# A change to a kernel

A Trainium2 kernel in raw Bass. Each change is traced through the code before it is run; then its result is given, and at the end why.

## The inputs

From the reference program:

~~~python
kernel_name = 'mk_recurrent_d1_jaxref_r4_57a778'
~~~

The reference program's inputs, by name, type and shape:

~~~text
L0_attn_x: float32 [16, 512, 256]
L0_attn_ln0_w: float32 [256]
L0_attn_ln0_b: float32 [256]
L0_attn_ln1_w: float32 [256]
L0_attn_ln1_b: float32 [256]
L0_attn_ln2_w: float32 [256]
L0_attn_ln2_b: float32 [256]
L0_attn_time_decay: float32 [256]
L0_attn_time_first: float32 [256]
L0_attn_tmk: float32 [256]
L0_attn_tmv: float32 [256]
L0_attn_tmr: float32 [256]
L0_attn_Wk: float32 [256, 256]
L0_attn_Wv: float32 [256, 256]
L0_attn_Wr: float32 [256, 256]
L0_attn_Wo: float32 [256, 256]
L0_attn_cmk: float32 [256]
L0_attn_cmr: float32 [256]
L0_attn_Wfk: float32 [1024, 256]
L0_attn_Wfr: float32 [256, 256]
L0_attn_Wfv: float32 [256, 1024]
L0_ffn_Wg: float32 [256, 8]
L0_ffn_W1: float32 [8, 256, 512]
L0_ffn_W2: float32 [8, 512, 256]
~~~

## The kernel

This version passes the check below. Parts that the changes do not touch are left out, as marked.

~~~python
from contextlib import ExitStack
import concourse.bass as bass
from concourse import mybir
F32 = mybir.dt.float32
I32 = mybir.dt.int32
F32R = mybir.dt.float32r
ALU = mybir.AluOpType
ACT = mybir.ActivationFunctionType
AX_X = mybir.AxisListType.X
ds = bass.ds
P = 128
ROUTER_ROUNDS = 3
BIT_ROUND = 4
SELECT_ROUND = BIT_ROUND + 7
LIST_ROUND = SELECT_ROUND + 1
# ... lines 16 to 32 left out
def rwkv_times_moe(nc, x, xT, vec, ln0_w, ln0_b, WkT, WvT, WrT, WoT, WfkT, WfrT, WfvT, Wg, W1, W2,
                   consts, tile_iota, token_ids, pad_rows, sorted_list, xs_rows, out):
    T, C = x.shape
    SEQ = 512
    NB = T // SEQ
    CH = C // P
    J = SEQ // P
# ... lines 40 to 48 left out
    LT = NTILE // (NB - LIST_ROUND)
    assert CH == 2 and J == 4 and E * NCH == P and NT >= NTILE + E - 1 and NT % RING == 0
    assert NB == 4 * (ROUTER_ROUNDS + 1) and BIT_ROUND == ROUTER_ROUNDS + 1 and NTILE % LT == 0
    with ExitStack() as ctx:
# ... lines 53 to 61 left out
        w0_bc = sb("w0_bc", [P, C])
        b0_bc = sb("b0_bc", [P, C])
# ... lines 64 to 105 left out
        hn = part(J * C).rearrange("p (j c) -> p j c", j=J)
        moe_end = at[0]
        x_in = part(J * C).rearrange("p (j c) -> p j c", j=J)
# ... lines 109 to 162 left out
        var_ready pow_ready bit_step bit_counted bit_summed route_step route_pe route_exp_in route_exp_out
        probs_turned routed pads_out list_cur list_scattered list_in w1_in w2_in
        x_in x_out s_out fetched x0_ready scaled0 embedded moments_step ln1_stats cf1_ready hn1_ready tr1_done
        h1_ready mix1_step mix1_done mixr_scaled mixr1_done proj_done kvr_ready wkv_step pre_done relu2_done exp_done att_done o_done
        x2_done ln2_step ln2_stats cf2_ready hn2_ready tr2_done h2_ready mix2_step mixk_done mixk_hi wfk_hi_done mix2_done mixr2_done
        kf_done relu_done sq_done fr_done sigf_done kv_done s_done s_mult rstd1_step rstd2_step
        rows_zeroed idx_ready s_idx_ready info_ready xn_done turned mlp_in_ready h_done gelu_done y_done tanh_done
        combine_step combined""".split()
        names += [f"{n}{i}" for n in ("gathered", "s_gathered") for i in range(RING)] + [f"rows_out{i}" for i in range(RING)]
        S = {n: sem(n) for n in names}
        def tile_row(b):
            return s_ring[:, ds((b & 3) * (J * C), J * C)]
        def wait_run(eng, s, value):
            eng.wait_ge(s, value)
            if not isinstance(value, int):
                eng.sem_inc(S["waited"])
        xT_k = xT.rearrange("(k p) t -> p k t", p=P)
        xrows = x.rearrange("(n p) c -> p n c", p=P)
        xs_store = xs_rows.rearrange("(n p) c -> p n c", p=P)
        y_ps = [psM[:, 2, 0:C], psR[:, 0:C]]
        def steps(eng, step):
            for t in range(-3, RING):
                step(t, t % RING, t // RING)
            with eng.Fori(1, NT // RING - 1) as g:
                for i in range(RING):
                    step(RING * g + i, i, g)
            for t in range(NT - RING, NT):
                step(t, t % RING, t // RING)
        block = ctx.enter_context(nc.Block())
        @block.sync
        def _(sp):
            def load_tokens(n):
                if n >= 2:
                    sp.wait_ge(S["a_stats"], n - 1)
                sp.dma_start(xa[n % 2], xrows[:, n * J:(n + 1) * J, :]).then_inc(S[f"xa_in{n % 2}"], 16)
            def load_channels(n):
                if n >= 2:
                    sp.wait_ge(S["logits_done"], n - 1)
                sp.dma_start(xta[n % 2], xT_k[:, :, n * SEQ:(n + 1) * SEQ]).then_inc(S[f"xta_in{n % 2}"], 16)
            def load_weights(ready, *pairs):
                for w_sb, w_dram in pairs:
                    sp.dma_start(w_sb, w_dram.rearrange("(k p) n -> p k n", p=P)).then_inc(S[ready], 16)
            load_tokens(0)
            sp.dma_start(x_in, xrows[:, 0:J, :]).then_inc(S["x_in"], 16)
            load_tokens(1)
            sp.dma_start(cst[:], consts[:, 0:5 * P].rearrange("p (i q) -> p i q", i=5)).then_inc(S["ident_in"], 16)
            sp.dma_start(wg_sb.rearrange("p (k e) -> p k e", k=CH),
                         Wg.rearrange("(k p) e -> p k e", p=P)).then_inc(S["wg_in"], 16)
            sp.dma_start(vecs[:], vec.rearrange("(c p) n -> p c n", p=P)).then_inc(S["params_in"], 16)
            sp.dma_start(w0_bc[:], ln0_w.partition_broadcast(P)).then_inc(S["params_in"], 16)
            sp.dma_start(b0_bc[:], ln0_b.partition_broadcast(P)).then_inc(S["params_in"], 16)
            load_channels(0)
            load_channels(1)
            load_weights("proj_w_in", (wk, WkT), (wv, WvT), (wr, WrT))
            for n in (2, 3):
                load_tokens(n)
                load_channels(n)
            load_weights("weights_in", (wo, WoT), (wfv, WfvT), (wfk, WfkT), (wfr, WfrT))
            sp.dma_start(erev, consts[:, 5 * P:5 * P + E]).then_inc(S["consts_in"], 16)
            sp.dma_start(iota_sb[0:1, :], tile_iota).then_inc(S["consts_in"], 16)
            sp.dma_start(ids_sb, token_ids).then_inc(S["consts_in"], 16)
            sp.dma_start(sorted_list, pad_rows).then_inc(S["pads_out"], 16)
            def load_x(b):
                sp.dma_start(x_in, xrows[:, ds(b * J, J), :]).then_inc(S["x_in"], 16)
                store_x(b)
            def store_x(b):
# ... lines 229 to 236 stand in the diff
                             tile_row(b).rearrange("p (j c) -> p j c", j=J)).then_inc(S["s_out"], 16)
            store_x(0)
            x_free(1)
            load_x(1)
            for n in (4, 5):
# ... lines 242 to 255 stand in the diff
                store_s(b - 3)
            sp.wait_ge(S["routed"], 1)
            for e in range(E):
                sp.dma_start(w2_sb.rearrange("p (e k f) -> p e k f", e=E, k=FK)[:, e],
                             W2[e].rearrange("(k p) f -> p k f", p=P)).then_inc(S["w2_in"], 16)
            store_s(NB - 3)
            sp.wait_ge(S["list_scattered"], 16 * NTILE)
            sp.dma_start(list_sb[:].rearrange("p n w -> p (n w)"),
                         sorted_list.rearrange("(p n) w -> p (n w)", p=P)).then_inc(S["list_in"], 16)
            sp.wait_ge(S["mix2_done"], NB)
            sp.wait_ge(S["mixr2_done"], NB)
            for e in range(E):
                sp.dma_start(w1_sb.rearrange("p (e k f) -> p e k f", e=E, k=CH)[:, e],
                             W1[e].rearrange("(k p) f -> p k f", p=P)).then_inc(S["w1_in"], 16)
            store_s(NB - 2)
            store_s(NB - 1)
        @block.gpsimd
        def _(pool):
            pool.memset(minus_half[:], -0.5).then_inc(S["pool_const"], 1)
            pool.wait_ge(S["pool_const"], 1)
            mv = mvA.rearrange("p (n s) -> p n s", s=2)
            sv = small.rearrange("p (k n) -> p k n", n=NTILE)
            def norm_scales(g, first, last):
                st = Steps(pool, S["pow_ready"], 8, g, S["waited"])
                n = slice(first * J, (last + 1) * J)
                mean, var, half = mv[:, n, 0], mv[:, n, 1], minus_half[:, n]
                scale0, offset0, r, offset = stats0[:, n, 0], stats0[:, n, 1], info[:, n, 2], info[:, n, 3]
                pool.wait_ge(S["a_step"], 2 * last + 2)
                st.then(pool.tensor_scalar(sv[:, 0, n], var, EPS, 1.0, ALU.add, ALU.mult))
                st.wait()
                st.then(pool.tensor_tensor(r, sv[:, 0, n], half, ALU.pow))
                st.wait()
                pool.tensor_tensor(sv[:, 1, n], var, r, ALU.mult)
                st.then(pool.tensor_scalar(sv[:, 2, n], mean, -1.0, 0.0, ALU.mult, ALU.add))
                st.wait()
                st.then(pool.tensor_tensor(sv[:, 3, n], sv[:, 1, n], r, ALU.mult))
                st.wait()
                st.then(pool.tensor_scalar(sv[:, 4, n], sv[:, 3, n], EPS, 1.0, ALU.add, ALU.mult))
                st.wait()
                st.then(pool.tensor_tensor(sv[:, 5, n], sv[:, 4, n], half, ALU.pow))
                st.wait()
                st.then(pool.tensor_tensor(scale0, sv[:, 5, n], r, ALU.mult))
                st.wait()
                pool.tensor_tensor(offset0, sv[:, 2, n], scale0, ALU.mult)
                st.then(pool.tensor_tensor(offset, sv[:, 2, n], r, ALU.mult))
                st.end()
            def add_to_list(b, half):
                wait_run(pool, S["list_cur"], b - (LIST_ROUND - 1))
                if isinstance(b, int) and b == LIST_ROUND:
                    pool.wait_ge(S["pads_out"], 16)
                for j in range(half * LT // 2, (half + 1) * LT // 2):
                    pool.indirect_dma_start(sorted_list[:, :], bass.IndirectOffsetOnAxis(place_cur[:, j:j + 1], axis=0),
                                            info_cur[:, j, :], None).then_inc(S["list_scattered"], 16)
            def rstd(b, stats, mv, lnw, cf, step, ready):
                st = Steps(pool, S[step], 2, b, S["waited"])
                wait_run(pool, S[stats], b + 1)
                pool.tensor_scalar(lnw[:, 0], mv[:, :, 1], EPS, 1.0, ALU.add, ALU.mult)
                st.then(pool.tensor_scalar(lnw[:, 1], mv[:, :, 0], -1.0, 0.0, ALU.mult, ALU.add))
                st.wait()
                st.then(pool.tensor_tensor(cf[:, 0], lnw[:, 0], minus_half[:, 0:J], ALU.pow))
                st.wait()
                pool.tensor_tensor(cf[:, 1], lnw[:, 1], cf[:, 0], ALU.mult).then_inc(S[ready], 1)
                st.end()
            def embed(b):
                wait_run(pool, S["x0_ready"], b + 1)
# ... lines 321 to 329 stand in the diff
                for c in range(CH):
                    ins = pool.tensor_scalar(dst[:, c], dmix[:, c], vecs[:, c, V[m]:V[m] + 1], 0.0, ALU.mult, ALU.add)
                ins.then_inc(S["mixr_scaled"], 1)
                wait_run(pool, S["mixr_scaled"], scaled)
                pool.tensor_tensor(dst, dst, hT[:, :, 0:SEQ], ALU.add).then_inc(S[done], 1)
            def mix_r1(b):
                mix_r(b, "mix1_step", mixA[:, 2], "tmr", "mixr1_done", 2 * b if not isinstance(b, int) or b else 1)
            def mix_r2(b):
                mix_r(b, "mix2_step", mixB_r, "cmr", "mixr2_done", 2 * b + (2 if isinstance(b, int) and b == NB - 1 else 3))
            def residual2(b):
                wait_run(pool, S["s_mult"], b + 1)
                xs = tile_row(b)
                pool.tensor_tensor(xs, xs, sigf, ALU.add).then_inc(S["s_done"], 1)
            def rstd1(b):
                rstd(b, "ln1_stats", mv1, lnw1, cf1, "rstd1_step", "cf1_ready")
            def rstd2(b):
                rstd(b, "ln2_stats", mv2, lnw2, cf2, "rstd2_step", "cf2_ready")
            def round_(b, ffn=True, listing=False, ahead=True):
                if ahead:
                    embed(b + 1)
                if listing:
                    add_to_list(b, 0)
                if ahead:
                    rstd1(b + 1)
                if listing:
                    add_to_list(b, 1)
                if ahead:
                    mix_r1(b + 1)
                rstd2(b)
                if ffn:
                    residual2(b - 1)
                mix_r2(b)
            norm_scales(0, 0, 0)
            embed(0)
            rstd1(0)
            norm_scales(1, 1, 3)
            mix_r1(0)
            for b in range(ROUTER_ROUNDS):
                round_(b, b > 0)
                norm_scales(b + 2, 4 * b + 4, 4 * b + 7)
            with pool.Fori(ROUTER_ROUNDS, LIST_ROUND) as b:
                round_(b)
            round_(LIST_ROUND, listing=True)
            with pool.Fori(LIST_ROUND + 1, NB - 1) as b:
                round_(b, listing=True)
            round_(NB - 1, listing=True, ahead=False)
            def gather(t, i, columns=slice(0, 2 * C), source=xs_rows[:, :]):
                wait_run(pool, S["idx_ready"], t + 1)
                pool.indirect_dma_start(rows[i][:, columns], None, source,
                                        bass.IndirectOffsetOnAxis(row_idx[i][:, 0:1], axis=0),
                                        bounds_check=T - 1, oob_is_err=False).then_inc(S[f"gathered{i}"], 16)
            def gather_s(t):
                pool.wait_ge(S["s_idx_ready"], 1)
                pool.indirect_dma_start(rows[t][:, C:2 * C], None, xs_rows.rearrange("t (h c) -> (t h) c", h=2),
                                        bass.IndirectOffsetOnAxis(s_idx[:, t:t + 1], axis=0),
                                        bounds_check=2 * T - 1, oob_is_err=False).then_inc(S[f"s_gathered{t}"], 16)
            def scatter(t, i):
                wait_run(pool, S["combined"], t + 1)
                pool.indirect_dma_start(out[:, :], bass.IndirectOffsetOnAxis(out_idx[i][:, 0:1], axis=0),
                                        out_t[i], None, bounds_check=T - 1, oob_is_err=False
                                        ).then_inc(S[f"rows_out{i}"], 16)
            pool.wait_ge(S["mix2_done"], NB)
            pool.wait_ge(S["mixr2_done"], NB)
            for i in range(RING):
                ins = pool.memset(rows[i], 0.0)
            ins.then_inc(S["rows_zeroed"], 1)
            pool.wait_ge(S["rows_zeroed"], 1)
            for t in range(RING):
                gather(t, t, slice(0, C), x[:, :])
            residual2(NB - 1)
            pool.wait_ge(S["x_out"], 16 * NB)
            pool.wait_ge(S["s_out"], 16 * NB)
            for t in range(RING):
                gather_s(t)
            with pool.Fori(0, NT // RING - 1) as g:
                for i in range(RING):
                    scatter(RING * g + i, i)
                    gather(RING * g + (RING + i), i)
            for i in range(RING):
                scatter(NT - RING + i, i)
            for i in range(RING):
                pool.wait_ge(S[f"rows_out{i}"], 16 * (NT // RING))
        @block.scalar
        def _(act):
            act.wait_ge(S["params_in"], 48)
# ... lines 415 to 425 stand in the diff
                wait_run(act, S[cf_ready], b + 1)
                xs = tile_row(b)
                for j in range(J):
                    ins = act.activation(hn[:, j], xs[:, j * C:(j + 1) * C], ACT.Identity,
                                         scale=cf[:, 0, j:j + 1], bias=cf[:, 1, j:j + 1])
                ins.then_inc(S[ready], 1)
            def affine(b, tr_done, w, bias, ready):
                wait_run(act, S[tr_done], b + 1)
                for c in range(CH):
                    act.activation(hT[:, c, 1:SEQ + 1], psT[:, c, :], ACT.Identity,
# ... lines 436 to 441 stand in the diff
                    wait_run(act, S["mixr2_done"], b - 1)
                affine(b, "tr1_done", "ln1_w", "ln1_b", "h1_ready")
            def norm2(b):
                if not (isinstance(b, int) and b == NB - 1):
                    wait_run(act, S["tr1_done"], b + 2)
                norm(b, cf2, "cf2_ready", "hn2_ready")
            def affine2(b):
                if not (isinstance(b, int) and b == NB - 1):
                    wait_run(act, S["mix1_done"], 2 * b + 4)
                    wait_run(act, S["mixr1_done"], b + 2)
                affine(b, "tr2_done", "ln2_w", "ln2_b", "h2_ready")
            def take_kvr(b, lo, hi):
                if lo == 0 and not (isinstance(b, int) and b == 0):
                    wait_run(act, S["att_done"], 2 * b)
                for u in range(lo, hi):
                    act.wait_ge(S["proj_done"], b * (3 * CH) + (u + 1))
                    dst, src = kvs[:, u // CH, u % CH, :], psM[:, u % 3, :]
                    if u // CH == 2:
                        act.activation(dst, src, ACT.Tanh, scale=0.5).then_inc(S["kvr_ready"], 1)
                    else:
                        act.activation(dst, src, ACT.Copy).then_inc(S["kvr_ready"], 1)
            def exps(b, c):
                wait_run(act, S["pre_done"], b * CH + (c + 1))
                act.activation(E2[c][:, 0], qb[c], ACT.Relu, bias=wneg[:, c:c + 1])
                act.activation(E2[c][:, 1], qb[c], ACT.Relu, bias=uneg[:, c:c + 1]).then_inc(S["relu2_done"], 1)
                act.activation(E1[c], E1[c], ACT.Exp).then_inc(S["exp_done"], 1)
                wait_run(act, S["relu2_done"], b * CH + (c + 1))
                act.activation(E2[c], E2[c], ACT.Exp, scale=-1.0).then_inc(S["exp_done"], 1)
            def split_mix(b, c):
                wait_run(act, S["mixk_done"], CH * b + (c + 1))
                act.activation(mix_hi[:, c], kx[:, c], ACT.Copy).then_inc(S["mixk_hi"], 1)
            def relu(b, h):
                if h == 0:
                    wait_run(act, S["tr2_done"], b + 1)
                act.wait_ge(S["kf_done"], b * HC + (h + 1))
                act.activation(kf2[:, h], psM[:, h % 3, :], ACT.Relu).then_inc(S["relu_done"], 1)
            def square(b, h):
                act.wait_ge(S["relu_done"], b * HC + (h + 1))
                act.activation(kf2[:, h], kf2[:, h], ACT.Square).then_inc(S["sq_done"], 1)
            def sigmoid_fr(b):
                if not (isinstance(b, int) and b == 0):
                    wait_run(act, S["s_done"], b)
                for u in range(2):
                    act.wait_ge(S["fr_done"], 2 * b + (u + 1))
                    act.activation(sigf[:, u * 512:(u + 1) * 512], psM[:, (HC + u) % 3, :],
                                   ACT.Tanh, scale=0.5).then_inc(S["sigf_done"], 1)
            def relus(b, lo, hi):
                for h in range(lo, hi):
# ... lines 490 to 499 stand in the diff
                    exps(b, 1)
                if softmax:
                    act.wait_ge(S["route_exp_in"], 1)
                    act.activation(probs, logits, ACT.Exp).then_inc(S["route_exp_out"], 1)
                if ffn:
                    relus(b - 1, 3, HC)
                    square(b - 1, HC - 1)
                if ahead:
                    norm1(b + 1)
                if ffn:
# ... lines 510 to 515 stand in the diff
                    take_kvr(b + 1, 2, 4)
                affine2(b)
                for c in range(CH):
                    if ahead:
                        take_kvr(b + 1, 4 + c, 5 + c)
                    split_mix(b, c)
            norm0(0)
            norm1(0)
            act.wait_ge(S["weights_in"], 16 * 4)
            act.activation(wfk_hi[:], wfk, ACT.Copy).then_inc(S["wfk_hi_done"], 1)
            affine1(0)
            take_kvr(0, 0, 2)
            exps(0, 0)
            take_kvr(0, 2, 4)
# ... lines 530 to 542 stand in the diff
            def xn(t, i, g):
                act.wait_ge(S[f"gathered{i}"], g * 16 + 16)
                wait_run(act, S["info_ready"], t + 1)
                if not (isinstance(t, int) and t < 2):
                    wait_run(act, S["turned"], t - 1)
                nf = info_t[i]
                act.activation(xn_t[i % 2], rows[i][:, 0:C], ACT.Identity, scale=nf[:, 2:3], bias=nf[:, 3:4]
                               ).then_inc(S["xn_done"], 1)
            def gelu(t, i):
                if not (isinstance(t, int) and t < 2):
                    wait_run(act, S["y_done"], t - 1)
                act.wait_ge(S["h_done"], t + 1)
                act.activation(hT_t[i % 2].rearrange("p f t -> p (f t)"), psM[:, i % 2, :], ACT.Gelu
                               ).then_inc(S["gelu_done"], 1)
            def tanh(t, i):
                if not (isinstance(t, int) and t < 2):
                    wait_run(act, S["combined"], t - 1)
                wait_run(act, S["y_done"], t + 1)
                act.activation(th_t[i % 2], y_ps[i % 2], ACT.Tanh, scale=info_t[i][:, 1:2]
                               ).then_inc(S["tanh_done"], 1)
            def step(t, i, g):
                if not isinstance(t, int) or -3 <= t < NT - 3:
                    xn(t + 3, (i + 3) % RING, g + (i + 3) // RING)
                if not isinstance(t, int) or -1 <= t < NT - 1:
                    gelu(t + 1, (i + 1) % RING)
                if not isinstance(t, int) or t >= 0:
                    tanh(t, i)
            steps(act, step)
        @block.tensor
        def _(pe):
            def router_weights():
                pe.wait_ge(S["wg_in"], 16)
                for k in range(CH):
                    ins = pe.matmul(psR[:, 0:E], ones, wg_sb[:, k * E:(k + 1) * E], start=(k == 0), stop=(k == CH - 1))
                ins.then_inc(S["wg_mean"], 1)
                pe.wait_ge(S["wg_ready"], 1)
            def router(n, q, g):
                pe.wait_ge(S[f"xta_in{q % 2}"], g * 16 + 16)
                if not (isinstance(n, int) and n < 4):
                    wait_run(pe, S["logits_kept"], n - 3)
                for j in range(J):
                    for k in range(CH):
                        ins = pe.matmul(psR[:, (q * J + j) * E:(q * J + j + 1) * E], xta[q % 2][:, k, j * P:(j + 1) * P],
                                        wgc[:, k * E:(k + 1) * E], start=(k == 0), stop=(k == CH - 1))
                ins.then_inc(S["logits_done"], 1)
            def router_point(b, point):
                router(b * 4 + (4 + point), point, b * 2 + (2 + point // 2))
            def sum_bit(b, point):
                pe.wait_ge(S["bit_counted"], (b - BIT_ROUND) * 4 + (point + 3))
                pe.matmul(psR[:, 0:1], esum, tiny[:, 4:5], start=True, stop=True).then_inc(S["bit_summed"], 1)
            def softmax(b, point):
                if point == 1:
                    pe.wait_ge(S["route_step"], R_PEXP)
                    for j in range(J):
                        ins = pe.transpose(psR[:, j * P:(j + 1) * P], pexp[:, j * P:(j + 1) * P], ident)
                    ins.then_inc(S["probs_turned"], 1)
                elif point >= 2:
                    sum_bit(b, point)
            def route(b, point):
                pe.wait_ge(S["route_step"], (R_COUNTS, R_SEL, R_ONEHOT, R_KEPT)[point])
# ... lines 603 to 614 left out
            def turn(b, ready, done):
                wait_run(pe, S[ready], b + 1)
                for c in range(CH):
                    for j in range(J):
                        ins = pe.transpose(psT[:, c, j * P:(j + 1) * P], hn[:, j, c * P:(c + 1) * P], ident)
# ... lines 620 to 624 left out
            def turn2(b):
                wait_run(pe, S["h1_ready"], CH * b + 2 * CH) if not (isinstance(b, int) and b == NB - 1) else None
                turn(b, "hn2_ready", "tr2_done")
# ... lines 628 to 659 left out
            def hidden(b, extra, rnd):
                wait_run(pe, S["mixk_hi"], CH * b + CH)
                for h in range(HC):
# ... lines 663 to 682 left out
                    if h == 5:
                        extra(rnd, 0)
# ... lines 685 to 702 left out
            def round_(b, extra, ffn=True, ahead=True):
                if ffn:
                    hidden(b - 1, extra, b)
                    receptance(b - 1)
                    extra(b, 1)
                    channel_out(b - 1, 0)
                    channel_out(b - 1, 1)
                else:
                    extra(b, 0)
                    extra(b, 1)
                if ahead:
                    turn1(b + 1)
                if ffn:
                    channel_out(b - 1, 2)
                project_out(b)
                if ffn:
                    channel_out(b - 1, 3)
                if ahead:
                    project(b + 1, 0)
                extra(b, 2)
                if ahead:
                    project(b + 1, 1)
                turn2(b)
                if ahead:
                    project(b + 1, 2)
                extra(b, 3)
# ... lines 729 to 736 left out
            round_(0, router_point, ffn=False)
            with pe.Fori(1, ROUTER_ROUNDS) as b:
                round_(b, router_point)
            round_(ROUTER_ROUNDS, softmax)
            with pe.Fori(BIT_ROUND, SELECT_ROUND) as b:
                round_(b, sum_bit)
            round_(SELECT_ROUND, route)
            with pe.Fori(LIST_ROUND, NB - 1) as b:
                round_(b, nothing)
            round_(NB - 1, nothing, ahead=False)
# ... lines 747 to 788 left out
        def _(v):
# ... lines 790 to 837 left out
            def scores():
# ... lines 839 to 846 left out
                v.wait_ge(S["pow_ready"], 8 * (ROUTER_ROUNDS + 2))
# ... lines 848 to 868 left out
            def try_bit(b, point):
                bits = 2 + point
                st = Steps(v, S["bit_step"], 3 * 4, b - BIT_ROUND, S["waited"])
                st.k = 3 * bits
                if isinstance(b, int) and b == ROUTER_ROUNDS and point == 2:
                    st.then(v.memset(t_f, 0.0))
                    st.then(v.memset(bit.bitcast(I32), 1 << 29))
                else:
                    wait_run(v, S["bit_summed"], (b - BIT_ROUND) * 4 + bits)
# ... lines 878 to 885 left out
            def softmax(b, point):
# ... lines 887 to 998 left out
            def list_part(b):
                n = b - LIST_ROUND
                if not (isinstance(b, int) and b == LIST_ROUND):
# ... lines 1002 to 1006 left out
            def listing(b, point):
                if point == 0:
                    list_part(b)
            def fetch(b):
                if not (isinstance(b, int) and b == 0):
                    wait_run(v, S["x0_ready"], b)
                v.tensor_copy(stats_cur[:].rearrange("p j s -> p (j s)"),
                              stats0[:].rearrange("p t s -> p (t s)")[:, ds(b * (2 * J), 2 * J)]
                              ).then_inc(S["fetched"], 1)
            def moments(b, mv, st, ready):
                xs = tile_row(b)
# ... lines 1018 to 1024 left out
            def moments1(b):
                st = Steps(v, S["moments_step"], 1, b, S["waited"])
                wait_run(v, S["embedded"], b + 1)
# ... lines 1028 to 1030 left out
                st = Steps(v, S[step], 1, b, S["waited"])
                for c in range(CH):
                    v.wait_ge(S[ready], CH * b + (c + 1))
                    ins = v.tensor_tensor(dmix[:, c], hT[:, c, 1:SEQ + 1], hT[:, c, 0:SEQ], ALU.subtract)
                st.then(ins)
                st.wait()
                for dst, m in outs:
                    for c in range(CH):
                        ins = v.scalar_tensor_tensor(dst[:, c], dmix[:, c], vecs[:, c, V[m]:V[m] + 1],
                                                     hT[:, c, 0:SEQ], ALU.mult, ALU.add)
                        if done == "mixk_done":
                            ins.then_inc(S[done], 1)
                    if done != "mixk_done":
                        ins.then_inc(S[done], 1)
                st.end()
            def mix1(b):
                if not (isinstance(b, int) and b < 2):
                    wait_run(v, S["mix2_done"], b - 1)
                    wait_run(v, S["mixr2_done"], b - 1)
                mix(b, "h1_ready", "mix1_step", [(mixA[:, 0], "tmk"), (mixA[:, 1], "tmv")], "mix1_done")
            def mix2(b):
                if not (isinstance(b, int) and b == NB - 1):
                    wait_run(v, S["mix1_done"], 2 * b + 4)
                    wait_run(v, S["mixr1_done"], b + 2)
                mix(b, "h2_ready", "mix2_step", [(kx, "cmk")], "mixk_done")
                for c in range(CH):
                    v.wait_ge(S["mixk_hi"], CH * b + (c + 1))
                    ins = v.tensor_tensor(mix_lo[:, c], kx[:, c], mix_hi[:, c].bitcast(F32), ALU.subtract)
                ins.then_inc(S["mix2_done"], 1)
            def wkv_before(b, c, st):
                k = kvs[:, 0, c, :]
                v.wait_ge(S["kvr_ready"], b * (3 * CH) + (c + 1))
                st.then(v.tensor_tensor_scan(pp[:, 1:SEQ + 1], wneg[:, c:c + 1].to_broadcast([P, SEQ]), k, -1e38,
                                             ALU.add, ALU.max))
                st.wait()
                st.then(v.tensor_tensor(qb[c], pp[:, 0:SEQ], k, ALU.subtract))
                st.wait()
                w, u = wneg[:, c:c + 1], uneg[:, c:c + 1]
                v.tensor_scalar(E1[c][:, 0], qb[c], w, 0.0, ALU.add, ALU.min)
                v.tensor_scalar(E1[c][:, 1], qb[c], u, 0.0, ALU.add, ALU.min).then_inc(S["pre_done"], 1)
            def wkv_after(b, c, st):
                e1, f1, e2, f2 = E1[c][:, 0], E1[c][:, 1], E2[c][:, 0], E2[c][:, 1]
                val = kvs[:, 1, c, :]
                v.wait_ge(S["exp_done"], b * (2 * CH) + (2 * c + 2))
                v.wait_ge(S["kvr_ready"], b * (3 * CH) + (CH + c + 1))
                v.tensor_tensor_scan(bb[:, 1:SEQ + 1], e1, e2, 0.0, ALU.mult, ALU.add)
                st.then(v.tensor_tensor(evb, e2, val, ALU.mult))
                st.wait()
                v.tensor_tensor_scan(aa[:, 1:SEQ + 1], e1, evb, 0.0, ALU.mult, ALU.add)
                v.tensor_tensor(t1b, f2, val, ALU.mult)
                st.then(v.tensor_tensor(qb[c], f1, bb[:, 0:SEQ], ALU.mult))
                st.wait()
                v.tensor_tensor(e1, f1, aa[:, 0:SEQ], ALU.mult)
                st.then(v.tensor_tensor(qb[c], qb[c], f2, ALU.add))
                st.wait()
                v.reciprocal(e2, qb[c])
                st.then(v.tensor_tensor(e1, e1, t1b, ALU.add))
                st.wait()
                st.then(v.tensor_tensor(e1, e1, e2, ALU.mult))
                st.wait()
                v.wait_ge(S["kvr_ready"], b * (3 * CH) + (2 * CH + c + 1))
                v.scalar_tensor_tensor(att[:, c], kvs[:, 2, c, :], 1.0, e1, ALU.add, ALU.mult
                                       ).then_inc(S["att_done"], 1)
            def wkv(b, extra, ahead):
                st = Steps(v, S["wkv_step"], 14, b, S["waited"])
                for c in range(CH):
                    wkv_before(b, c, st)
                for c in range(CH):
                    if c == 0 and not (isinstance(b, int) and b == 0):
                        wait_run(v, S["o_done"], b)
                    extra(b, c)
                    if c == 1 and ahead:
                        moments1(b + 1)
                    wkv_after(b, c, st)
                st.end()
            def residual1(b):
                st = Steps(v, S["ln2_step"], 1, b, S["waited"])
                v.wait_ge(S["o_done"], b + 1)
                xs = tile_row(b)
                v.tensor_tensor(xs, xs, psM[:, 1:3, :].rearrange("p b n -> p (b n)"), ALU.add).then_inc(S["x2_done"], 1)
                wait_run(v, S["x2_done"], b + 1)
                moments(b, mv2, st, "ln2_stats")
                st.end()
            def residual2(b):
                v.wait_ge(S["kv_done"], J * b + J)
# ... lines 1116 to 1124 stand in the diff
                residual1(b)
                extra(b, 2)
                if ffn:
                    residual2(b - 1)
                extra(b, 3)
                mix2(b)
            statistics(0, 0, 0)
            router_weights()
            v.wait_ge(S["pow_ready"], 8)
            fetch(0)
            statistics(1, 1, 0)
            statistics(2, 0, 1)
            moments1(0)
            statistics(3, 1, 1)
# ... lines 1139 to 1156 stand in the diff
                v.tensor_copy(row_idx[i][:], index_of(t)).then_inc(S["idx_ready"], 1)
            def take_info(t, i):
                src = list_sb[:, t, :] if isinstance(t, int) else list_sb[:, ds(t, 1), :].rearrange("p n w -> p (n w)")
                v.tensor_copy(info_t[i][:], src.bitcast(F32)).then_inc(S["info_ready"], 1)
            def mlp_input(t, i):
                src = expert_at[0:1, t:t + 1] if isinstance(t, int) else expert_at[0:1, ds(t, 1)]
                w = v.value_load(src, min_val=0, max_val=(E - 1) * CH * F)
                if not (isinstance(t, int) and t < 2):
                    wait_run(v, S["h_done"], t - 1)
                v.tensor_copy(w1_t[i % 2].rearrange("p k f -> p (k f)"), w1_sb[:, ds(w, CH * F)])
                v.wait_ge(S["turned"], t + 1)
                v.tensor_copy(xnT[i % 2].rearrange("p k t -> p (k t)"), psT[:, i % 2, 0:C]
                              ).then_inc(S["mlp_in_ready"], 1)
            def combine(t, i, g):
                st = Steps(v, S["combine_step"], 2, t, S["waited"])
                th = th_t[i % 2]
                wait_run(v, S["tanh_done"], t + 1)
                if isinstance(t, int) and t < RING:
                    v.wait_ge(S[f"s_gathered{i}"], 16)
                v.tensor_copy(out_idx[i][:], index_of(t))
                st.then(v.scalar_tensor_tensor(out_t[i], y_ps[i % 2], info_t[i][:, 1:2],
                                               rows[i][:, C:2 * C], ALU.mult, ALU.mult))
                st.wait()
                st.then(v.scalar_tensor_tensor(th, th, 1.0, out_t[i], ALU.add, ALU.mult))
                st.wait()
                v.tensor_tensor(out_t[i], th, rows[i][:, 0:C], ALU.add).then_inc(S["combined"], 1)
                st.end()
            def step(t, i, g):
                if not isinstance(t, int) or t < NT - 3:
                    mlp_input(t + 3, (i + 3) % RING)
                if not isinstance(t, int) or t >= 0:
                    if not (isinstance(t, int) and t < RING):
                        wait_run(v, S[f"rows_out{i}"], g * 16)
                    combine(t, i, g)
                    if not isinstance(t, int) or t < NT - RING:
                        take_index(t + RING, i)
                if not isinstance(t, int) or t < NT - 4:
                    take_info(t + 4, (i + 4) % RING)
            v.wait_ge(S["list_in"], 16)
            for t in range(RING):
                take_index(t, t)
            take_info(0, 0)
            v.tensor_scalar(s_idx[:], list_sb[:, 0:RING, 0], 2.0, 1.0, ALU.mult, ALU.add).then_inc(S["s_idx_ready"], 1)
            residual2(NB - 1)
            v.wait_ge(S["w1_in"], 16 * E)
            steps(v, step)
def kernel(**inputs):
    import numpy as np
    import concourse.bacc as bacc
    from concourse.bass_utils import run_bass_kernel_spmd
    a = {k: np.asarray(v) for k, v in inputs.items()}
    x = np.ascontiguousarray(a["L0_attn_x"]).reshape(-1, a["L0_attn_x"].shape[-1])
    T, C = x.shape
    E = a["L0_ffn_Wg"].shape[1]
    names = dict(ln1_w="ln1_w", ln1_b="ln1_b", ln2_w="ln2_w", ln2_b="ln2_b", decay="time_decay",
                 first="time_first", tmk="tmk", tmv="tmv", tmr="tmr", cmk="cmk", cmr="cmr")
    p = np.arange(P)
    same = p[:, None] % E == p[None, :] % E
    consts = np.concatenate([
        p[:, None] == p[None, :], same, same & (p[:, None] < p[None, :]), p[:, None] <= p[None, :],
# ... lines 1217 to 1242 left out
~~~

## The check

Each version is built for the chip and then run in the instruction-level simulator with its race detector on. The run must end, and the outputs must be finite and agree with the reference within bounds. A version can fail by a data race, a semaphore race, a deadlock, NaN or inf, wrong values, a read of memory that it has not written, or a refusal by the build. The simulator fills memory that was never written with NaN and refuses most reads of bytes that still belong to an earlier tile.

## Change 1, to the kernel above

~~~diff
--- before.py
+++ after.py
@@ -229,8 +229,7 @@
                 wait_run(sp, S["x_in"], b * 16 + 16)
                 sp.dma_start(xs_store[:, ds(b * J, J), 0:C], x_in).then_inc(S["x_out"], 16)
             def x_free(b):
-                wait_run(sp, S["x0_ready"], b)
-                wait_run(sp, S["x_out"], b * 16)
+                wait_run(sp, S["embedded"], b)
             def store_s(b):
                 wait_run(sp, S["s_done"], b + 1)
                 sp.dma_start(xs_store[:, ds(b * J, J), C:2 * C],
@@ -242,14 +241,16 @@
                 load_tokens(n)
                 load_channels(n)
             for b in range(ROUTER_ROUNDS):
+                if b + 2 == 4:
+                    store_s(0)
+                    sp.wait_ge(S["s_out"], 16)
+                x_free(b + 2)
+                load_x(b + 2)
                 for n in range(4 * b + 6, min(4 * b + 10, NB)):
                     load_tokens(n)
                     load_channels(n)
-                    if b + 2 <= ROUTER_ROUNDS and n == 4 * b + 7:
-                        x_free(b + 2)
-                        load_x(b + 2)
-            store_s(0)
-            with sp.Fori(4, NB) as b:
+            store_s(1)
+            with sp.Fori(5, NB) as b:
                 x_free(b)
                 wait_run(sp, S["s_out"], (b - 3) * 16)
                 load_x(b)
@@ -321,9 +322,9 @@
                 if isinstance(b, int) and b == 0:
                     pool.wait_ge(S["params_in"], 48)
                 over_j = lambda a: a[:].rearrange("p (o c) -> p o c", o=1).to_broadcast([P, J, C])
-                pool.tensor_tensor(hn, hn, over_j(w0_bc), ALU.mult).then_inc(S["scaled0"], 1)
+                pool.tensor_tensor(x_in, x_in, over_j(w0_bc), ALU.mult).then_inc(S["scaled0"], 1)
                 wait_run(pool, S["scaled0"], b + 1)
-                pool.tensor_tensor(tile_row(b).rearrange("p (j c) -> p j c", j=J), hn, over_j(b0_bc), ALU.add
+                pool.tensor_tensor(tile_row(b).rearrange("p (j c) -> p j c", j=J), x_in, over_j(b0_bc), ALU.add
                                    ).then_inc(S["embedded"], 1)
             def mix_r(b, step, dst, m, done, scaled):
                 wait_run(pool, S[step], b + 1)
@@ -415,11 +416,9 @@
             act.activation(wneg[:], vecs[:, :, V["decay"]], ACT.Exp).then_inc(S["decay_exp"], 1)
             def norm0(b):
                 wait_run(act, S["fetched"], b + 1)
-                wait_run(act, S["x_in"], 16 * b + 16)
-                if not (isinstance(b, int) and b < 2):
-                    wait_run(act, S["tr2_done"], b - 1)
+                wait_run(act, S["x_out"], 16 * b + 16)
                 for j in range(J):
-                    ins = act.activation(hn[:, j], x_in[:, j], ACT.Identity,
+                    ins = act.activation(x_in[:, j], x_in[:, j], ACT.Identity,
                                          scale=stats_cur[:, j, 0:1], bias=stats_cur[:, j, 1:2])
                 ins.then_inc(S["x0_ready"], 1)
             def norm(b, cf, cf_ready, ready):
@@ -436,6 +435,8 @@
                                    scale=vecs[:, c, V[w]:V[w] + 1], bias=vecs[:, c, V[bias]:V[bias] + 1]
                                    ).then_inc(S[ready], 1)
             def norm1(b):
+                if not (isinstance(b, int) and b < 2):
+                    wait_run(act, S["tr2_done"], b - 1)
                 norm(b, cf1, "cf1_ready", "hn1_ready")
             def affine1(b):
                 if not (isinstance(b, int) and b < 2):
@@ -490,10 +491,8 @@
                     relu(b, h)
                     if h:
                         square(b, h - 1)
-            def round_(b, ffn, ahead, softmax=False):
+            def round_(b, ffn=True, ahead=True, softmax=False, further=True):
                 if ffn:
-                    if ahead:
-                        norm0(b + 1)
                     relus(b - 1, 0, 1)
                     exps(b, 0)
                     relus(b - 1, 1, 3)
@@ -510,6 +509,8 @@
                     sigmoid_fr(b - 1)
                 if ahead:
                     affine1(b + 1)
+                    if further:
+                        norm0(b + 2)
                     take_kvr(b + 1, 0, 2)
                 norm2(b)
                 if ahead:
@@ -530,13 +531,14 @@
             exps(0, 1)
             norm0(1)
             take_kvr(0, 4, 6)
-            round_(0, False, True)
+            round_(0, ffn=False)
             with act.Fori(1, ROUTER_ROUNDS) as b:
-                round_(b, True, True)
-            round_(ROUTER_ROUNDS, True, True, softmax=True)
-            with act.Fori(BIT_ROUND, NB - 1) as b:
-                round_(b, True, True)
-            round_(NB - 1, True, False)
+                round_(b)
+            round_(ROUTER_ROUNDS, softmax=True)
+            with act.Fori(BIT_ROUND, NB - 2) as b:
+                round_(b)
+            round_(NB - 2, further=False)
+            round_(NB - 1, ahead=False)
             relus(NB - 1, 0, HC)
             square(NB - 1, HC - 1)
             sigmoid_fr(NB - 1)
@@ -1116,9 +1118,9 @@
                 v.wait_ge(S["sigf_done"], 2 * b + 2)
                 v.scalar_tensor_tensor(sigf, sigf, 1.0, psKV[:].rearrange("p b n -> p (b n)"), ALU.add, ALU.mult
                                        ).then_inc(S["s_mult"], 1)
-            def round_(b, extra, ffn=True, ahead=True):
-                if ahead:
-                    fetch(b + 1)
+            def round_(b, extra, ffn=True, ahead=True, further=True):
+                if further:
+                    fetch(b + 2)
                 wkv(b, extra, ahead)
                 if ahead:
                     mix1(b + 1)
@@ -1139,18 +1141,21 @@
             mix1(0)
             prepare()
             v.wait_ge(S["pow_ready"], 16)
+            fetch(1)
             round_(0, router_point, ffn=False)
-            with v.Fori(1, ROUTER_ROUNDS) as b:
+            for b in range(1, ROUTER_ROUNDS):
+                if b + 2 == 4:
+                    v.wait_ge(S["pow_ready"], 24)
                 round_(b, router_point)
-            v.wait_ge(S["pow_ready"], 24)
             round_(ROUTER_ROUNDS, softmax)
             with v.Fori(BIT_ROUND, SELECT_ROUND) as b:
                 round_(b, try_bit)
             round_(SELECT_ROUND, route)
             round_(LIST_ROUND, route)
-            with v.Fori(LIST_ROUND + 1, NB - 1) as b:
+            with v.Fori(LIST_ROUND + 1, NB - 2) as b:
                 round_(b, listing)
-            round_(NB - 1, listing, ahead=False)
+            round_(NB - 2, listing, further=False)
+            round_(NB - 1, listing, ahead=False, further=False)
             def index_of(t):
                 return list_sb[:, t, 0:1] if isinstance(t, int) else list_sb[:, ds(t, 1), 0:1].rearrange("p n w -> p (n w)")
             def take_index(t, i):
~~~

### Trace

1. The hunks in order.
 - sync `x_free(b)`: waits on `x0_ready` ≥ b and `x_out` ≥ 16b become one wait, `embedded` ≥ b.
 - sync loop: the loads of x_in for tiles 2, 3 and 4 move to the head of the Python loop, `store_s(0)` with `s_out` ≥ 16 goes before load 4, then `store_s(1)`, then `Fori(5, NB)`.
 - pool `embed`: the scale is in place in x_in, and the add reads x_in (was hn).
 - act `norm0`: waits for `x_out` ≥ 16b+16, works in place in x_in, and loses `tr2_done`. `norm1` gains `tr2_done` ≥ b-1.
 - act `round_`: `norm0(b+1)` at the head goes, `norm0(b+2)` comes after `affine1(b+1)`. The last rounds are peeled.
 - vector `round_`: `fetch(b+1)` becomes `fetch(b+2)`, `fetch(1)` is added before round 0, the `pow_ready` 24 wait moves, and the loops are re-split.

2. Sizes. NB = 4*(3+1) = 16, LIST_ROUND = 12, ROUTER_ROUNDS = 3, NTILE = 64 (scores waits pow_ready 8*5 = 40, five groups). The act rounds are 0; 1, 2; 3; 4..13; 14; 15. norm0 indices: 0 and 1 in the prologue, round b gives b+2, so round 13 gives 15, and round 14 has further=False. Round 15 has ahead=False, so norm0 is not reached. Vector: fetch 0, 1, then b+2 for rounds 0..13 (0; 1, 2; 3; 4..10; 11; 12; 13; 14 no; 15 no). `SELECT_ROUND` = 11, `LIST_ROUND` = 12, Fori(13, 14) is one trip. All 16 are covered on both sides.

3. x_in life cycle for tile b: load raises x_in to 16(b+1). store_x waits for that and stores to xs_rows, x_out 16(b+1). norm0(b) waits x_out ≥ 16b+16, then writes x_in. Does the store still read while norm0 writes? Full count means it landed, so it has read. Can x_out at 16(b+1) be met early by two stores in flight? Store b+1 needs load b+1, which needs embedded ≥ b+1, after norm0(b). One store only is in flight.

4. norm0(b) no longer waits on x_in itself; the load is ordered through sync's wait on x_in before the store and then x_out. Transitive order holds. norm0 each j reads and writes the same [128, C] slice, elementwise at one address, in order; j slices are disjoint.

5. Pool embed(b): waits x0_ready ≥ b+1, incremented on the last of four activations. Are the earlier three complete by then? ScalarE is strict FIFO and the passing code used this same last-instruction signal with hn. The tensor_tensor in place: same access pattern for in and out. `scaled0` ≥ b+1 orders the add after. The add reads x_in, writes tile_row(b), and increments `embedded`. Load b+1 waits embedded ≥ b+1 since `x_free(b)` for load b waits for b: embed(b-1) gives b. So x_in is free, and norm0(b-1) and store b-1 are upstream of it. Closed.

6. The layout of x_in and hn: both are `part(J * C)` views [P, 4, 256]; `moe_end = at[0]` stands between them, so x_in lies past the MoE region. Is x_in overlaid by rows or others in the MoE phase? The layout there is unchanged, and last use of x_in, embed(15), comes in pool round 14, before all MoE work on pool.

7. Is hn safe? Formerly norm0 wrote hn and norm1 wrote after embed. Now norm1(b+1) needs turn2(b-1) to have read hn: tr2_done ≥ b, and the code waits `tr2_done` ≥ (b+1)-1 = b. For b+1 = 1: the `b < 2` branch skips, with norm1(1) in round 0. The prior hn use is turn1(0), read by tensor. Is norm1(1) after tr1_done ≥ 1? affine1(0) waits tr1_done ≥ 1 in the act prologue. Closed. norm1 also waits cf1_ready. norm2(b) waits tr1_done ≥ b+2 as before.

8. The statistics operand stats_cur: fetch(b) waits x0_ready ≥ b, so norm0(b-1) has read it. norm0(b) waits fetched ≥ b+1. fetch(1) waits x0_ready ≥ 1; norm0(0) gives it. The source stats0 for tile b is written by norm_scales: group g=0 tile 0, g=1 tiles 1..3 (`pow_ready` 16), g=2 (called after pool round 0) tiles 4..7, g=3 (after round 1) tiles 8..11, g=4 (after round 2) tiles 12..15. Fetch(1): pow_ready ≥ 16 precedes it. Fetch(2), (3) in rounds 0, 1: covered. Fetch(4) in round 2: wait 24. fetch(8) is in round 6, and scores waits for pow_ready ≥ 40, presumably in round 3 softmax after `fetch(5)`; fetch(8) follows it. Its call is on left-out lines, but the earlier code needed the same for fetch(8) in round 7, one round later.

9. Could there be a cycle through pow_ready ≥ 24? Vector round 2 waits before `fetch(4)`. norm_scales(2) on pool comes after pool round_(0), needing `a_step` ≥ 16, from statistics(4..7). Where are these computed? Left-out extras: prologue has statistics 0..3, and router points in round b presumably do 4b+4.. . Round 0 extras give 4..7. Pool round_(0): embed(1), rstd1(1), mix_r1(1), rstd2(0), mix_r2(0). mix_r2(0) waits mix2_step from vector mix2(0), at vector round 0's end; and mixr_scaled. All before vector round 2. No cycle.

10. Cycle test on the new earlier norm0. Act round b: norm0(b+2) waits fetched ≥ b+3 and x_out ≥ 16(b+3). Vector fetch(b+2) at its round head waits x0_ready ≥ b+2, norm0(b+1) in act round b-1: fine. x_out(b+2) needs load b+2, needing embedded ≥ b+2: embed(b+1), at the head of pool round b, needing x0_ready ≥ b+2 and pool round b-1's end, mix_r2(b-1), which waits on vector mix2(b-1) (end of vector round b-1) and act affine2(b-1) in act round b-1. All precede.

11. tile_row reuse. embed(b+1) writes ring slot (b+1)&3, needing s_out for tile b-3 stored. The guard is indirect: sync load_x(b) waits s_out ≥ 16(b-3), before x_in and so norm0(b) and embed(b). For b = 4: s_out ≥ 16 before load 4: tile 0 stored. b = 5: wait ≥ 32. The Fori body on sync: `x_free(b)`, s_out ≥ 16(b-3), load_x(b), store_s(b-3): at b = 5 it stores tile 2, having stored 0 and 1. Load 5 then waits s_out ≥ 32, satisfied by store_s(1). At b=15 it stores 12, then store_s(13), (14), (15) follow: consistent with NB-3.

12. Does `store_s(0)` in the loop, before loads of router tiles, deadlock? ROUTER loop b=0: x_free(2), load 2, tokens 6..9; b=1: x_free(3), load 3, tokens 10..13; b=2: store_s(0), load 4, then tokens 14, 15. store_s(0) waits s_done ≥ 1: pool residual2(0) in pool round 1. That needs s_mult from vector residual2(0) in vector round 1. Router extras of vector round 1 need tokens 8..11, pe likewise; tokens 10, 11 are issued at b=1, after x_free(3) = embedded ≥ 3: embed(2) at the head of pool round 1. That waits x0_ready ≥ 3, norm0(2) in act round 0, and pool norm_scales(2), which needs statistics 4..7, loaded: 4, 5 earlier and 6, 7 at b=0 after embedded ≥ 2, embed(1), head of pool round 0. No dependence on tokens 10+. Fine.

13. Tokens 8, 9 at b=0 wait a_stats ≥ 8, 7-ish: load_tokens(9) waits a_stats ≥ 8, statistics 0..7, vector round 0. load_channels(9) waits logits_done ≥ 8, routers 4..7 of pe round 0. At b=0, then, sync passes on to x_free(3) only after vector and pe round 0 extras. Does anything in act round 0 need load 3? norm0(2) needs only load 2, issued first. Load 3 is for norm0(3) in act round 1. Tokens 12, 13 wait a_stats ≥ 11, 12: statistics 8..11 in round 1. But act round 1's norm0(3) needs only load 3, issued before. Then b=2: store_s(0) needs s_done ≥ 1 (pool round 1), then load 4 for norm0(4), act round 2. sync reaches it after round 1 extras and pool round 1.

14. Is pool residual2(0) blocked? In pool round 1 it follows embed(2), rstd1(2), mix_r1(2), rstd2(1). rstd1(2) needs moments1(2) in vector round 1, mix_r1(2) needs h1_ready of affine1(2), act round 1 before norm0(3). rstd2(1) needs vector residual1(1). Act round 1 holds norm0(3) before take_kvr(2) and norm2(1): it needs load 3, x_free(3)= embedded ≥ 3, early in pool round 1. Good. Act round 2: norm0(4) waits load 4 after s_done ≥ 1 of pool round 1, not needing act round 2 past norm0: sigmoid_fr(0), needed by s_mult 1, is in act round 1. No cycle. Tokens 14, 15 wait a_stats ≥ 14 at most, round 2 statistics 12, 13, and router 12, 13 in pe round 2 at points 0, 1. Those follow load 4 in issue, and PE's round 2 point 2, 3 need tokens 14, 15. Tokens 15 waits logits_done ≥ 14: points 0, 1 done. Closed.

15. Steady state: sync at Fori b=k waits embedded ≥ k, s_out ≥ 16(k-3), load k, store_x(k), then store_s(k-3), s_done ≥ k-2, pool round k-2 residual2(k-3). norm0(k) is in act round k-2. Load k needs s_out 16(k-3), thus s_done ≥ k-3, from pool round k-3. No hold. Store_s(k-3) blocks sync until pool round k-2's residual2, which needs act round k-2 sigmoid_fr(k-3), located before norm0(k), and norm2(k-2)? rstd2(k-2) needs only vector residual1(k-2), which needs o_done and so kvr of tile k-2, taken in round k-3. Closed. The w2 loads wait for `routed`, after the Fori as before; are they needed before? Store_s(13) follows.

16. x_free on tile 1: `x_free(1)` = embedded ≥ 1. embed(0) needs x0_ready ≥ 1, x_out ≥ 16 from store_x(0), issued before. The sync waits sit before load_tokens(4). norm_scales(0) needs a_step of tile 0 only. Vector statistics 0..3 need tokens issued earlier. Closed.

17. Semaphore races: `embedded` is incremented by pool alone; `x_out` by one store at a time. The `waited` increments on register waits: static Python loops now emit fewer. The Vector loop of rounds 1, 2 unrolled passes integers: `isinstance(b, int) and b == ROUTER_ROUNDS` branches stay false, router extras for int b lie partly in left-out lines; round 0 used them with int too. Mix1(b+1) with b=1 gives 2, so the wait is taken. Act NB-2 = 14 as int: affine2 and norm2 test NB-1 only. Vector listing(14) with int: list_part tests LIST_ROUND only; its slicing lines are left out, and round 15 already used an int.

18. Final weighing. Values are algebraically the same. The riskiest new accesses are norm0's in-place write on x_in, closed by `x_out` ≥ 16b+16, and norm1's write to hn, closed by `tr2_done` ≥ b-1. The ring slot at tile 4 is closed by `s_out` ≥ 16. No fault follows from the printed lines; the forecast is a pass, with residual risk in the left-out extras.

Verdict before the run: it passes the check (chance of passing: 84 in 100).

### Result

The version deadlocked.

~~~text
DeadlockException: Deadlock detected!
simulate(): machine quiescent with 47 timeline(s) still parked — deadlock:
  core 0 I-1013: parked on SemWait { wait: SyncWait { sync_type: semaphore, id: 158, ant_name: Some("pre_done"), wait_mode: sem_ge_imm, wait_value: Some(1), wait_reg: None }, receive_overhead_ns: 8 }
  core 0 I-2142: parked on SemWait { wait: SyncWait { sync_type: semaphore, id: 156, ant_name: Some("kvr_ready"), wait_mode: sem_ge_imm, wait_value: Some(3), wait_reg: None }, receive_overhead_ns: 29 }
[cut]
~~~

## Trying a fix

The scalar engine's `exps(0, 0)` waits for `pre_done` ≥ 1. `kvr_ready` ≥ 3 is likely the tensor engine's `project(0)`, on left-out lines, since only `take_kvr(0, 0, 2)` has run. The message is cut there. `pre_done` comes from `wkv(0)`, but the new `fetch(b + 2)` stands before it: in round 0, `fetch(2)` waits for `x0_ready` ≥ 2. The second increment is `norm0(1)`, which the scalar prologue places after `exps(0, 0)` and `exps(0, 1)`. That closes a cycle; step 10 checked later rounds only, where `norm0(b+1)` lies in round b-1. The repair must put `norm0(1)` ahead of the first `exps`, yet after `affine1(0)`, since `fetch(1)` follows `mix1(0)`. Moving `norm0(1)` keeps the early fetch; later rounds already have that order.

~~~diff
--- before.py
+++ after.py
@@ -527,8 +527,8 @@
             affine1(0)
             take_kvr(0, 0, 2)
+            norm0(1)
             exps(0, 0)
             take_kvr(0, 2, 4)
             exps(0, 1)
-            norm0(1)
             take_kvr(0, 4, 6)
             round_(0, ffn=False)
~~~

`norm0(1)` needs `fetched` ≥ 2, from `fetch(1)` before vector round 0, and `x_out` ≥ 32, behind `embed(0)`. Neither needs `exps`, so `x0_ready` reaches 2 and `fetch(2)` passes. No count changes, and `norm0` touches only `x_in`. The wait cycles of rounds 1 to 3 come out open on a recount. A hidden fault in the left-out extras or the re-split loops remains possible, but a pass is more likely. Chance of passing: 85 in 100.

The patched version passed the check.

The pass confirms the cycle and its cure: `norm0(1)` no longer waits behind either `exps`. It was not run on a chip. That `project(0)` is parked rests on left-out lines. The printed part of the message shows Scalar's wait; Vector's wait in `fetch(2)` follows from the printed code. `norm0(1)` does not touch only `x_in`: it also reads `stats_cur`, which `fetch(2)` cannot overwrite before `x0_ready` ≥ 2. Moving `norm0(1)` is not the only repair: by the printed lines, `fetch(2)` placed after `wkv(0)` would open this cycle too (not run). The whole change stays; `exps(0, 0)` now also waits for tile 1's load and store. Before `take_kvr(0, 0, 2)`, as `round_` orders it, looks like another place, but it was not run, and `prepare()`, which precedes `fetch(1)`, is on left-out lines.

## Why change 1 failed

A wait can be met only if the work that raises its semaphore is not queued, directly or through another engine, behind that wait. The rule comes from the code's semaphore waits and in-order queues. The passing kernel kept it because `fetch(1)` at the head of round 0 needed only `norm0(0)`, before any `exps`. The Trainium skill's page on debugging hangs lists unsatisfiable semaphore waits as a cause, so a chip would hang too (not run).

The trace in hindsight. Step 10 went wrong. It says that `fetch(b+2)` "at its round head waits x0_ready ≥ b+2, norm0(b+1) in act round b-1: fine". At b = 0 there is no act round -1: `norm0(1)` sat in Scalar's hand-written prologue. The steady case was checked and the first trip assumed to match.

Three printed places would have shown it: the diff context `exps(0, 1)` / `norm0(1)`, the wait at the head of `exps`, and `wkv` starting with `wkv_before` after the new `fetch(b + 2)`. Step 2 had listed both engines' indices and proved only that each is covered, not the order. Step 8 treated `fetch(2)` as a question of `stats0` being written and closed it with "covered"; it had stated the general `x0_ready` wait but did not trace it for `fetch(2)`. Step 9's "All before vector round 2. No cycle" likewise took the completion of vector round 0 for granted.

The verdict in step 18 rested on these, and its "No fault follows from the printed lines" is false: every wait of the cycle is printed. The patched version changes only the prologue's order, which is the part that the trace left unwritten.

To carry over. When a software-pipelined step with a wait is moved further ahead, write out trip 0 against the peeled prologue of the engine that satisfies the wait, and check that this prologue does not itself wait, ahead of the step that satisfies it, on work now queued behind the moved step.
